# A change to a kernel

A Trainium2 kernel in Tile. Each change is traced through the code before it is run; then its result is given, and at the end why.

## The inputs

From the reference program:

~~~python
kernel_name = 'mk_flamingo_gated_d1_seqx_r8_ee8ec2'
~~~

The reference program's inputs, by name, type and shape:

~~~text
x: float32 [32, 128, 128]
ctx_1024: float32 [32, 128, 128]
g_xattn: float32 [1]
g_ffn: float32 [1]
L0_xattn_Wqkv: float32 [128, 384]
L0_xattn_bqkv: float32 [384]
L0_xattn_Wqkv_aux: float32 [128, 384]
L0_xattn_bqkv_aux: float32 [384]
L0_xattn_Wo: float32 [128, 128]
L0_xattn_bo: float32 [128]
L0_xattn_g: float32 [16]
L0_ffn_gate_w: float32 [64, 128]
L0_ffn_gate_bias: float32 [64]
L0_ffn_We_gate: float32 [64, 128, 64]
L0_ffn_We_up: float32 [64, 128, 64]
L0_ffn_We_down: float32 [64, 64, 128]
L0_ffn_Ws_gate: float32 [128, 64]
L0_ffn_Ws_up: float32 [128, 64]
L0_ffn_Ws_down: float32 [64, 128]
~~~

## The kernel

This version passes the check below.

~~~python
import math
from contextlib import ExitStack
import concourse.bass as bass
import concourse.tile as tile
from concourse import mybir
from concourse.bass import ts
from concourse.masks import make_identity
from concourse._compat import with_exitstack
F32 = mybir.dt.float32
AF = mybir.ActivationFunctionType
ALU = mybir.AluOpType
AX = mybir.AxisListType
PSUM = bass.MemoryType.PSUM
P = 128
H = 16
DH = 8
SLOT = 32
MX = 2 * DH
BG = 4
E = 64
F = 64
NPAIR = E // 2
PQ = 4
NG, TG, TOPK = 8, 4, 8
ROUTE_SCALE = 2.5
BIG = 3.0e38
EPS = 1e-5
@with_exitstack
def gated_block_kernel(
    ctx: ExitStack,
    tc: tile.TileContext,
    x: bass.AP,
    ctx_1024: bass.AP,
    g_xattn: bass.AP,
    g_ffn: bass.AP,
    Wqkv: bass.AP,
    bqkv: bass.AP,
    Wqkv_aux: bass.AP,
    bqkv_aux: bass.AP,
    Wo: bass.AP,
    bo: bass.AP,
    g_head: bass.AP,
    gate_w: bass.AP,
    gate_bias: bass.AP,
    We_gate: bass.AP,
    We_up: bass.AP,
    We_down: bass.AP,
    Ws_gate: bass.AP,
    Ws_up: bass.AP,
    Ws_down: bass.AP,
    out: bass.AP,
):
    nc = tc.nc
    B, S, D = x.shape
    NBLK = B // BG
    TB = BG * S
    const = ctx.enter_context(tc.tile_pool(name="const", bufs=1))
    keep = ctx.enter_context(tc.tile_pool(name="keep", bufs=1))
    dram = ctx.enter_context(tc.tile_pool(name="dram", bufs=1, space=bass.MemoryType.DRAM))
    ictx = ExitStack()
    init = ictx.enter_context(tc.tile_pool(name="init", bufs=1))
    x_sb = []
    for bg in range(NBLK):
        t = keep.tile([P, BG, D], F32, tag=f"x{bg}", name=f"x{bg}")
        x_sb.append(t)
        nc.sync.dma_start(out=t, in_=x[bg * BG : (bg + 1) * BG].rearrange("b t d -> t b d"))
    wqkv_sb = const.tile([P, 3 * D], F32, name="wqkv_sb")
    nc.scalar.dma_start(out=wqkv_sb, in_=Wqkv)
    wqkva_sb = const.tile([P, 3 * D], F32, name="wqkva_sb")
    nc.scalar.dma_start(out=wqkva_sb, in_=Wqkv_aux)
    wo_sb = const.tile([P, D], F32, name="wo_sb")
    for r in range(2):
        for g in range(4):
            p0, h0 = r * 64 + g * MX, g * SLOT + r * MX
            nc.scalar.dma_start(out=wo_sb[p0 : p0 + MX, :], in_=Wo[h0 : h0 + MX, :])
    gw_sb = init.tile([E, D], F32, name="gw_sb")
    nc.scalar.dma_start(out=gw_sb, in_=gate_w)
    brow = init.tile([1, 2, 3 * D], F32, name="brow")
    nc.scalar.dma_start(out=brow[:, 0, :], in_=bqkv.unsqueeze(0))
    nc.scalar.dma_start(out=brow[:, 1, :], in_=bqkv_aux.unsqueeze(0))
    def load_rows(src, n, name, pool=const):
        t = pool.tile([P, n], F32, name=name)
        nc.scalar.dma_start(out=t, in_=src.partition_broadcast(P))
        return t
    gx = load_rows(g_xattn, 1, "gx", init)
    gf = load_rows(g_ffn, 1, "gf", init)
    gh = load_rows(g_head, H, "gh", init)
    bv_bc = load_rows(bqkv[2 * D : 3 * D], D, "bv_bc", init)
    bva_bc = load_rows(bqkv_aux[2 * D : 3 * D], D, "bva_bc", init)
    bo_bc = load_rows(bo, D, "bo_bc", init)
    gb_bc = load_rows(gate_bias, E, "gb_bc")
    wg_sb = keep.tile([P, E, F], F32, name="wg_sb")
    wu_sb = keep.tile([P, E, F], F32, name="wu_sb")
    wd_sb = keep.tile([P, NPAIR, D], F32, name="wd_sb")
    wsg_sb = keep.tile([P, F], F32, name="wsg_sb")
    wsu_sb = keep.tile([P, F], F32, name="wsu_sb")
    wsd_sb = keep.tile([F, D], F32, name="wsd_sb")
    def load_expert_weights(step):
        e0, e1 = step * E // NBLK, (step + 1) * E // NBLK
        p0, p1 = e0 // 2, e1 // 2
        nc.gpsimd.dma_start(out=wg_sb[:, e0:e1, :], in_=We_gate[e0:e1].rearrange("e d f -> d e f"))
        nc.gpsimd.dma_start(out=wu_sb[:, e0:e1, :], in_=We_up[e0:e1].rearrange("e d f -> d e f"))
        nc.gpsimd.dma_start(
            out=wd_sb[:, p0:p1, :],
            in_=We_down[e0:e1].rearrange("(p e) f d -> (e f) p d", e=2),
        )
        if step == 0:
            nc.gpsimd.dma_start(out=wsg_sb, in_=Ws_gate)
            nc.gpsimd.dma_start(out=wsu_sb, in_=Ws_up)
            nc.gpsimd.dma_start(out=wsd_sb, in_=Ws_down)
    ident = const.tile([P, P], F32, name="ident")
    make_identity(nc, ident)
    one = init.tile([1, 1], F32, name="one")
    nc.gpsimd.memset(one, 1.0)
    eps_t = const.tile([P, 1], F32, name="eps_t")
    nc.gpsimd.memset(eps_t, EPS)
    mhalf = const.tile([P, BG], F32, name="mhalf")
    nc.gpsimd.memset(mhalf, -0.5)
    lower = const.tile([P, NG, NG], F32, name="lower")
    nc.gpsimd.memset(lower, 1.0)
    nc.gpsimd.affine_select(
        out=lower,
        in_=lower,
        compare_op=ALU.is_gt,
        fill=0.0,
        base=0,
        pattern=[[1, NG], [-1, NG]],
        channel_multiplier=0,
    )
    tgx = const.tile([P, 1], F32, name="tgx")
    nc.scalar.activation(tgx, gx, AF.Tanh)
    tgf = const.tile([P, 1], F32, name="tgf")
    nc.scalar.activation(tgf, gf, AF.Tanh)
    gcoef = init.tile([P, 2, H], F32, name="gcoef")
    nc.scalar.activation(gcoef[:, 1, :], gh, AF.Sigmoid)
    nc.vector.tensor_scalar(gcoef[:, 0, :], gcoef[:, 1, :], -1.0, 1.0, ALU.mult, ALU.add)
    wv_sb = const.tile([P, 2, D], F32, name="wv_sb")
    for kind, w in enumerate((wqkv_sb, wqkva_sb)):
        nc.vector.tensor_tensor(
            wv_sb[:, kind].rearrange("p (h e) -> p h e", e=DH),
            w[:, 2 * D : 3 * D].rearrange("p (h e) -> p h e", e=DH),
            gcoef[:, kind, :].unsqueeze(2).to_broadcast([P, H, DH]),
            ALU.mult,
        )
    nc.vector.tensor_scalar(wo_sb, wo_sb, tgx, None, ALU.mult)
    cv = init.tile([P, 2, 2, 4, MX], F32, name="cv")
    for kind, bias in enumerate((bv_bc, bva_bc)):
        for r in range(2):
            nc.vector.tensor_tensor(
                cv[:, kind, r].rearrange("p g (j e) -> p g j e", e=DH),
                bias.rearrange("p (g r j e) -> p r g j e", r=2, j=2, e=DH)[:, r],
                gcoef[:, kind, :]
                .rearrange("p (g r j) -> p r g j", r=2, j=2)[:, r]
                .unsqueeze(3)
                .to_broadcast([P, 4, 2, DH]),
                ALU.mult,
            )
    cvs = init.tile([P, D], F32, name="cvs")
    nc.vector.tensor_tensor(
        cvs,
        cv[:, 0].rearrange("p r g e -> p (r g e)"),
        cv[:, 1].rearrange("p r g e -> p (r g e)"),
        ALU.add,
    )
    wpad = const.tile([P, 3, 2, 4, SLOT], F32, name="wpad")
    nc.gpsimd.memset(wpad, 0.0)
    bpad = init.tile([1, 3, 2, 4, SLOT], F32, name="bpad")
    nc.gpsimd.memset(bpad, 0.0)
    nc.gpsimd.memset(bpad[:, 1:3, :, :, MX : MX + 1], 1.0)
    for n, (w, br, off) in enumerate(((wqkv_sb, 0, 0), (wqkv_sb, 0, D), (wqkva_sb, 1, D))):
        nc.vector.tensor_copy(
            wpad[:, n, :, :, 0:MX],
            w[:, off : off + D].rearrange("p (g r e) -> p r g e", r=2, e=MX),
        )
        nc.vector.tensor_copy(
            bpad[:, n, :, :, 0:MX],
            brow[:, br, off : off + D].rearrange("p (g r e) -> p r g e", r=2, e=MX),
        )
    blk = init.tile([P, H, DH], F32, name="blk")
    nc.gpsimd.memset(blk, 1.0)
    for base, step, mult in ((0, -DH, 1), (DH - 1, DH, -1)):
        nc.gpsimd.affine_select(
            out=blk,
            in_=blk,
            compare_op=ALU.is_ge,
            fill=0.0,
            base=base,
            pattern=[[step, H], [0, DH]],
            channel_multiplier=mult,
        )
    mask = const.tile([P, 4], F32, name="mask")
    nc.vector.tensor_reduce(
        mask, blk[:, :, 0].rearrange("p (g j) -> p j g", j=4), AX.X, ALU.add
    )
    bcol = const.tile([P, 3, 2], F32, name="bcol")
    gwT = const.tile([P, E], F32, name="gwT")
    tgbo = const.tile([P, D], F32, name="tgbo")
    with tc.tile_pool(name="ps_init", bufs=1, space=PSUM) as psi:
        bps = psi.tile([P, 6], F32, name="bps")
        for n in range(3):
            for r in range(2):
                nc.tensor.matmul(
                    bps[:, n * 2 + r : n * 2 + r + 1],
                    bpad[:, n, r].rearrange("p g e -> p (g e)"),
                    one,
                    start=True,
                    stop=True,
                )
        nc.vector.tensor_copy(bcol.rearrange("p n r -> p (n r)"), bps)
        gps = psi.tile([P, E], F32, name="gps")
        nc.tensor.transpose(gps, gw_sb, ident[:E, :E])
        nc.vector.tensor_copy(gwT, gps)
        cps = psi.tile([P, D], F32, name="cps")
        nc.tensor.transpose(cps, cvs, ident)
        cvT = init.tile([P, D], F32, name="cvT")
        nc.vector.tensor_copy(cvT, cps)
        bops = psi.tile([P, D], F32, name="bops")
        nc.tensor.matmul(bops, cvT, wo_sb, start=True, stop=True)
        nc.vector.scalar_tensor_tensor(tgbo, bo_bc, tgx, bops, ALU.mult, ALU.add)
    ictx.close()
    def ln_stats(pool, src, mv):
        st = pool.tile([P, nc.vector.BN_STATS_DIM], F32, tag="bnst", name="bnst", bufs=4)
        nc.vector.bn_stats(st, src)
        nc.vector.bn_aggr(mv, st)
    def ln_rstd(mv, rstd):
        nc.scalar.activation(rstd, mv[:, :, 1], AF.Sqrt, bias=eps_t)
        nc.vector.reciprocal(rstd, rstd)
    mv2 = [keep.tile([P, BG, 2], F32, tag=f"mv2_{i}", name=f"mv2_{i}") for i in range(NBLK)]
    rs2 = [keep.tile([P, BG], F32, tag=f"rs2_{i}", name=f"rs2_{i}") for i in range(NBLK)]
    with ExitStack() as actx:
        fix = actx.enter_context(tc.tile_pool(name="fix", bufs=1))
        lp = actx.enter_context(tc.tile_pool(name="lp", bufs=2))
        work = actx.enter_context(tc.tile_pool(name="work", bufs=2))
        ps_s = actx.enter_context(tc.tile_pool(name="ps_s", bufs=3, space=PSUM))
        ps_m = actx.enter_context(tc.tile_pool(name="ps_m", bufs=2, space=PSUM))
        vpads = [
            [fix.tile([P, BG, 4, 4, SLOT], F32, tag=f"v{n}_{kind}", name=f"v{n}_{kind}") for kind in range(2)]
            for n in range(2)
        ]
        for pair in vpads:
            for t in pair:
                nc.gpsimd.memset(t, 0.0)
                tv = t.rearrange("p i g (r j) e -> p (i g r) j e", j=2)
                for j in range(2):
                    nc.gpsimd.memset(tv[:, :, j, MX + j : MX + j + 1], 1.0)
        nmpads = [fix.tile([P, 4, 4, SLOT], F32, tag=f"nm{n}", name=f"nm{n}") for n in range(3)]
        for t in nmpads:
            nc.gpsimd.memset(t, 0.0)
        def bank(name):
            return ps_m.tile([P, 512], F32, tag="m", name=name)
        def banks(name):
            return ps_s.tile([P, 2, 512], F32, tag="s", name=name)
        groups = {}
        halves = {}
        def prepare(bg):
            ctx_sb = lp.tile([P, BG, D], F32, tag="ctx", name=f"ctx{bg}")
            nc.sync.dma_start(
                out=ctx_sb, in_=ctx_1024[bg * BG : (bg + 1) * BG].rearrange("b t d -> t b d")
            )
            load_expert_weights(bg)
            mv = lp.tile([P, BG, 2], F32, tag="mv", name=f"mv{bg}")
            rs = lp.tile([P, BG], F32, tag="rs", name=f"rs{bg}")
            for i in range(BG):
                ln_stats(work, x_sb[bg][:, i, :], mv[:, i, :])
                if i == 1:
                    yield
            nc.gpsimd.tensor_scalar(rs, mv[:, :, 1], EPS, None, ALU.add)
            nc.gpsimd.tensor_tensor(rs, rs, mhalf, ALU.pow)
            xn = lp.tile([P, BG, D], F32, tag="xn", name=f"xn{bg}", bufs=1)
            for i in range(BG):
                nc.gpsimd.tensor_scalar(
                    xn[:, i, :],
                    x_sb[bg][:, i, :],
                    mv[:, i, 0:1],
                    rs[:, i : i + 1],
                    ALU.subtract,
                    ALU.mult,
                )
            yield
            tp = banks(f"tp{bg}")
            for n, src in enumerate((xn, ctx_sb)):
                for i in range(BG):
                    nc.tensor.transpose(tp[:, n, ts(i, P)], src[:, i, :], ident)
            srcT = lp.tile([P, 2, TB], F32, tag="srcT", name=f"srcT{bg}", bufs=1)
            nc.scalar.copy(srcT, tp)
            nc.gpsimd.tensor_tensor(
                x_sb[bg], x_sb[bg], tgbo.unsqueeze(1).to_broadcast([P, BG, D]), ALU.add
            )
            yield
            qkk = [
                lp.tile([P, 2, TB], F32, tag=f"qk{n}", name=f"qk{bg}_{n}") for n in range(3)
            ]
            for n, kind in enumerate((0, 0, 1)):
                pp = banks(f"pp{bg}_{n}")
                for r in range(2):
                    nc.tensor.matmul(
                        pp[:, r],
                        wpad[:, n, r].rearrange("p g e -> p (g e)"),
                        srcT[:, kind],
                        start=True,
                        stop=True,
                    )
                    nc.scalar.activation(
                        qkk[n][:, r], pp[:, r], AF.Identity, bias=bcol[:, n, r : r + 1]
                    )
                yield
            vs = vpads[bg % 2]
            vp = banks(f"vp{bg}")
            for kind in range(2):
                for i in range(BG):
                    nc.tensor.matmul(
                        vp[:, kind, ts(i, D)],
                        srcT[:, kind, ts(i, P)],
                        wv_sb[:, kind],
                        start=True,
                        stop=True,
                    )
                v4 = vp[:, kind].rearrange("p (ig r j e) -> p ig r j e", r=2, j=2, e=DH)
                o4 = vs[kind].rearrange("p i g (r j) e -> p (i g) r j e", j=2)
                for j in range(2):
                    nc.scalar.copy(
                        o4[:, :, :, j, j * DH : (j + 1) * DH], v4[:, :, :, j, :]
                    )
                yield
            groups[bg] = (qkk[0], (qkk[1], qkk[2]), vs)
            for h in range(2):
                t = [lp.tile([P, 2, 2, 2 * S], F32, tag=f"bd{n}", name=f"bd{bg}_{h}_{n}") for n in range(3)]
                for n in (1, 0, 2):
                    for j in range(2):
                        nc.gpsimd.tensor_scalar(
                            t[n][:, :, j, :],
                            qkk[n][:, :, ts(h, 2 * S)],
                            mask[:, j : j + 1],
                            None,
                            ALU.mult,
                        )
                    if h == 0 or n == 2:
                        yield
                halves[2 * bg + h] = t
        def unit_parts(u):
            b, kind = divmod(u, 2)
            bg, i = divmod(b, BG)
            q, ks, vs = groups[bg]
            bd = halves[b // 2]
            return b, kind, i, q, ks[kind], vs[kind], bd[0], bd[1 + kind]
        nm_of = {}
        def scores_max(u, gp):
            b, kind, i, q, k, v, qbd, kbd = unit_parts(u)
            nm = nmpads[u % 3]
            sp = ps_s.tile([P, 2, 4, S], F32, tag="s", name=f"sp{u}_{gp}")
            for r in range(2):
                for gg in range(2):
                    p0 = (2 * gp + gg) * SLOT
                    nc.tensor.matmul(
                        sp[:, gg, 2 * r : 2 * r + 2, :],
                        q[p0 : p0 + MX, r, ts(i, S)],
                        kbd[p0 : p0 + MX, r, :, ts(i % 2, S)],
                        start=True,
                        stop=True,
                    )
            nc.vector.tensor_reduce(
                nm[:, :, 2 * gp : 2 * gp + 2, MX].rearrange("p b g -> p g b"),
                sp,
                AX.X,
                ALU.max,
                negate=True,
            )
            nm_of[u] = nm
        qa_of = {}
        def queries(u):
            b, kind, i, q, k, v, qbd, kbd = unit_parts(u)
            nm = nm_of.pop(u)
            nt = bank(f"nt{u}")
            for n in range(4):
                nc.tensor.transpose(
                    nt[:, ts(n, S)], nm[:, n].rearrange("p g e -> p (g e)"), ident
                )
            qa = work.tile([P, 2, 2, S], F32, tag="qa", name=f"qa{u}")
            nc.vector.tensor_tensor(
                qa,
                nt.rearrange("p (r j s) -> p r j s", r=2, j=2),
                qbd[:, :, :, ts(i % 2, S)],
                ALU.add,
            )
            qa_of[u] = qa
        p_of = {}
        def softmax(u):
            b, kind, i, q, k, v, qbd, kbd = unit_parts(u)
            qa = qa_of.pop(u)
            pt = work.tile([P, 4, 4, S], F32, tag="pt", name=f"pt{u}")
            for gp in range(2):
                sp = ps_s.tile([P, 2, 4, S], F32, tag="s", name=f"st{u}_{gp}")
                for r in range(2):
                    for gg in range(2):
                        p0 = (2 * gp + gg) * SLOT
                        nc.tensor.matmul(
                            sp[:, gg, 2 * r : 2 * r + 2, :],
                            k[p0 : p0 + MX + 1, r, ts(i, S)],
                            qa[p0 : p0 + MX + 1, r],
                            start=True,
                            stop=True,
                        )
                nc.scalar.activation(
                    pt[:, 2 * gp : 2 * gp + 2], sp, AF.Exp, scale=1.0 / math.sqrt(DH)
                )
            p_of[u] = pt
        op_of = {}
        def values(u):
            b, kind, i, q, k, v, qbd, kbd = unit_parts(u)
            pt = p_of.pop(u)
            if kind == 0:
                op_of[b] = bank(f"op{b}")
            op = op_of[b].rearrange("p (k r s) -> p k r s", k=2, r=2)
            for r in range(2):
                for j in range(2):
                    for g in range(4):
                        nc.tensor.matmul(
                            op[g * SLOT : (g + 1) * SLOT, kind, r],
                            v[:, i, g, 2 * r + j, :],
                            pt[:, g, 2 * r + j, :],
                            start=j == 0,
                            stop=j == 1,
                        )
            if kind == 0:
                return
            osb = work.tile([P, 4, S], F32, tag="osb", name=f"osb{b}")
            nc.scalar.copy(osb.rearrange("p n s -> p (n s)"), op_of.pop(b))
            return osb
        def divide(b, osb):
            ot = bank(f"ot{b}")
            for n in range(4):
                nc.tensor.transpose(ot[:, ts(n, S)], osb[:, n, :], ident)
            oh = ot.rearrange("p (n e) -> p n e", e=SLOT)
            rd = work.tile([P, H, 2], F32, tag="rd", name=f"rd{b}")
            nc.vector.reciprocal(rd, oh[:, :, MX : MX + 2])
            at = work.tile([P, H, 2, DH], F32, tag="at", name=f"at{b}")
            nc.vector.tensor_tensor(
                at,
                oh[:, :, 0:MX].rearrange("p n (j e) -> p n j e", e=DH),
                rd.unsqueeze(3).to_broadcast([P, H, 2, DH]),
                ALU.mult,
            )
            mix = work.tile([P, D], F32, tag="mix", name=f"mix{b}")
            af = at.rearrange("p n j e -> p (n j e)")
            nc.gpsimd.tensor_tensor(mix, af[:, 0:D], af[:, D : 2 * D], ALU.add)
            return mix
        def project(b, mix):
            bg, i = divmod(b, BG)
            mt = bank(f"mt{b}")
            nc.tensor.transpose(mt[:, 0:S], mix, ident)
            msb = work.tile([P, S], F32, tag="msb", name=f"msb{b}")
            nc.scalar.copy(msb, mt[:, 0:S])
            yp = bank(f"yp{b}")
            nc.tensor.matmul(yp[:, 0:D], msb, wo_sb, start=True, stop=True)
            nc.vector.tensor_tensor(
                x_sb[bg][:, i, :], yp[:, 0:D], x_sb[bg][:, i, :], ALU.add
            )
            ln_stats(work, x_sb[bg][:, i, :], mv2[bg][:, i, :])
        for _ in prepare(0):
            pass
        NU = 2 * B
        steps = iter(())
        got, mixed = None, None
        for u in range(NU + 4):
            if u % (2 * BG) == 0 and u // (2 * BG) + 1 < NBLK:
                for _ in steps:
                    pass
                steps = prepare(u // (2 * BG) + 1)
            if u < NU:
                scores_max(u, 0)
            if 0 <= u - 1 < NU:
                queries(u - 1)
            if u < NU:
                scores_max(u, 1)
            if mixed is not None:
                project(*mixed)
                mixed = None
            if got is not None:
                mixed = (got[0], divide(*got))
                got = None
            next(steps, None)
            if 0 <= u - 1 < NU:
                softmax(u - 1)
            next(steps, None)
            if 0 <= u - 2 < NU:
                osb = values(u - 2)
                if osb is not None:
                    got = ((u - 2) // 2, osb)
            if u % (2 * BG) == 2 * BG - 1:
                for _ in steps:
                    pass
        assert got is None
        if mixed is not None:
            project(*mixed)
    with ExitStack() as mctx:
        fix = mctx.enter_context(tc.tile_pool(name="mfix", bufs=1))
        rt = mctx.enter_context(tc.tile_pool(name="rt", bufs=2))
        cwp = mctx.enter_context(tc.tile_pool(name="cwp", bufs=3))
        hp = mctx.enter_context(tc.tile_pool(name="hp", bufs=3))
        ps_g = mctx.enter_context(tc.tile_pool(name="ps_g", bufs=2, space=PSUM))
        ps_u = mctx.enter_context(tc.tile_pool(name="ps_u", bufs=3, space=PSUM))
        ps_y = mctx.enter_context(tc.tile_pool(name="ps_y", bufs=1, space=PSUM))
        ps_m = mctx.enter_context(tc.tile_pool(name="ps_m2", bufs=2, space=PSUM))
        def bank(name):
            return ps_m.tile([P, 512], F32, tag="m", name=name)
        for t in range(NBLK):
            ln_rstd(mv2[t], rs2[t])
        xT, scores = [], []
        for t in range(NBLK):
            xn = rt.tile([P, BG, D], F32, tag="xn2", name=f"xn2_{t}")
            for i in range(BG):
                nc.vector.tensor_scalar(
                    xn[:, i, :],
                    x_sb[t][:, i, :],
                    mv2[t][:, i, 0:1],
                    rs2[t][:, i : i + 1],
                    ALU.subtract,
                    ALU.mult,
                )
            tp = bank(f"xtp{t}")
            for i in range(BG):
                nc.tensor.transpose(tp[:, ts(i, P)], xn[:, i, :], ident)
            xt = fix.tile([P, TB], F32, tag=f"xT{t}", name=f"xT{t}")
            nc.vector.tensor_copy(xt, tp)
            lg = bank(f"lg{t}")
            for i in range(BG):
                nc.tensor.matmul(lg[:, ts(i, E)], xt[:, ts(i, P)], gwT, start=True, stop=True)
            sc = fix.tile([P, BG, E], F32, tag=f"sc{t}", name=f"sc{t}")
            nc.scalar.activation(sc.rearrange("p t e -> p (t e)"), lg[:, 0 : BG * E], AF.Sigmoid)
            xT.append(xt)
            scores.append(sc)
        w_dram = [
            dram.tile([E, TB], F32, tag=f"wd{t}", name=f"w_dram{t}") for t in range(NBLK)
        ]
        V = nc.vector
        def route(t):
            def new(shape, tag):
                return rt.tile([P, *shape], F32, tag=tag, name=f"{tag}_{t}")
            s = scores[t]
            sb = new([BG, E], "sb")
            V.tensor_tensor(sb, s, gb_bc.unsqueeze(1).to_broadcast([P, BG, E]), ALU.add)
            v = sb.rearrange("p t (g m) -> p (t g) m", g=NG)
            G = BG * NG
            hi, lo = new([G, 4], "hi4"), new([G, 4], "lo4")
            V.tensor_tensor(hi, v[:, :, 0:4], v[:, :, 4:8], ALU.max)
            V.tensor_tensor(lo, v[:, :, 0:4], v[:, :, 4:8], ALU.min)
            yield
            for m in (2, 1):
                h2, l2, mn = new([G, m], f"hi{m}"), new([G, m], f"lo{m}"), new([G, m], f"mn{m}")
                V.tensor_tensor(mn, hi[:, :, 0:m], hi[:, :, m : 2 * m], ALU.min)
                V.tensor_tensor(l2, lo[:, :, 0:m], lo[:, :, m : 2 * m], ALU.max)
                V.tensor_tensor(h2, hi[:, :, 0:m], hi[:, :, m : 2 * m], ALU.max)
                V.tensor_tensor(l2, l2, mn, ALU.max)
                hi, lo = h2, l2
                yield
            gs = new([BG, NG], "gs")
            V.tensor_tensor(
                gs.rearrange("p t g -> p (t g)"), hi[:, :, 0], lo[:, :, 0], ALU.add
            )
            other = gs.unsqueeze(2).to_broadcast([P, BG, NG, NG])
            own = gs.unsqueeze(3).to_broadcast([P, BG, NG, NG])
            gt, eq = new([BG, NG, NG], "gt"), new([BG, NG, NG], "eq")
            V.tensor_tensor(gt, other, own, ALU.is_gt)
            V.tensor_tensor(eq, other, own, ALU.is_equal)
            yield
            V.tensor_tensor(
                eq, eq, lower.unsqueeze(1).to_broadcast([P, BG, NG, NG]), ALU.mult
            )
            V.tensor_tensor(gt, gt, eq, ALU.add)
            yield
            gm = new([G], "gm")
            V.tensor_reduce(gm, gt.rearrange("p t i j -> p (t i) j"), AX.X, ALU.add)
            V.tensor_scalar(gm, gm, float(TG), None, ALU.is_lt)
            pen = new([G], "pen")
            V.tensor_scalar(pen, gm, BIG, -BIG, ALU.mult, ALU.add)
            yield
            mk = new([BG, E], "mk")
            mkg = mk.rearrange("p t (g m) -> p (t g) m", g=NG)
            V.tensor_tensor(mkg, v, gm.unsqueeze(2).to_broadcast([P, G, E // NG]), ALU.mult)
            V.tensor_tensor(mkg, mkg, pen.unsqueeze(2).to_broadcast([P, G, E // NG]), ALU.add)
            yield
            rp = new([BG, E], "rp")
            for i in range(BG):
                top = rt.tile([P, TOPK], F32, tag="top", name=f"top{t}_{i}", bufs=4)
                V.max(top, mk[:, i, :])
                V.match_replace(rp[:, i, :], top, mk[:, i, :], -3.3e38)
                if i % 2:
                    yield
            tw = new([BG, E], "tw")
            V.tensor_tensor(tw, rp, mk, ALU.not_equal)
            V.tensor_tensor(tw, tw, s, ALU.mult)
            yield
            den = new([BG], "den")
            V.tensor_reduce(den, tw, AX.X, ALU.add)
            V.tensor_scalar(den, den, 1e-20, None, ALU.add)
            V.reciprocal(den, den)
            V.tensor_tensor(tw, tw, den.unsqueeze(2).to_broadcast([P, BG, E]), ALU.mult)
            V.tensor_scalar(tw, tw, ROUTE_SCALE, None, ALU.mult)
            yield
            wp = bank(f"wp{t}")
            for i in range(BG):
                nc.tensor.transpose(wp[0:E, ts(i, P)], tw[:, i, :], ident)
            wT = rt.tile([E, TB], F32, tag="wT", name=f"wT{t}")
            nc.scalar.copy(wT, wp[0:E, :])
            nc.sync.dma_start(out=w_dram[t], in_=wT)
        def load_weights(t, n):
            cw = cwp.tile([P, PQ, TB], F32, tag="cw", name=f"cw{t}_{n}")
            rows = w_dram[t].rearrange("(n p e) t -> n e p t", p=PQ, e=2)
            for e in range(2):
                nc.sync.dma_start(
                    out=cw[e * F : (e + 1) * F], in_=rows[n, e].partition_broadcast(F)
                )
            return cw
        def down(t, yp, n, h):
            nc.tensor.matmul(
                yp,
                wd_sb[:, n, :] if n < NPAIR else wsd_sb,
                h if n < NPAIR else h[0:F],
                start=n == 0,
                stop=n == NPAIR,
            )
        def finish(t, yp):
            ysb = hp.tile([P, TB], F32, tag="ysb", name=f"ysb{t}", bufs=2)
            nc.scalar.activation(ysb, yp, AF.Identity, scale=tgf)
            yt = bank(f"yt{t}")
            for i in range(BG):
                nc.tensor.transpose(yt[:, ts(i, P)], ysb[:, ts(i, P)], ident)
            osb = hp.tile([P, BG, D], F32, tag="osb2", name=f"osb2_{t}", bufs=2)
            nc.vector.tensor_tensor(
                osb.rearrange("p t d -> p (t d)"),
                yt,
                x_sb[t].rearrange("p t d -> p (t d)"),
                ALU.add,
            )
            nc.sync.dma_start(
                out=out[t * BG : (t + 1) * BG].rearrange("b t d -> t b d"), in_=osb
            )
        for _ in route(0):
            pass
        LAG = 2
        waiting = []
        cws = {}
        for t in range(NBLK):
            yp = ps_y.tile([P, TB], F32, tag="y", name=f"y{t}")
            steps = route(t + 1) if t + 1 < NBLK else iter(())
            for n in range(NPAIR + 1):
                m = P if n < NPAIR else F
                if n < NPAIR and n % PQ == 0:
                    cws[n // PQ] = load_weights(t, n // PQ)
                gp = ps_g.tile([P, TB], F32, tag="g", name=f"g{t}_{n}")
                up = ps_u.tile([P, TB], F32, tag="u", name=f"u{t}_{n}")
                for dst, wr, ws in ((gp, wg_sb, wsg_sb), (up, wu_sb, wsu_sb)):
                    lhsT = (
                        wr[:, 2 * n : 2 * n + 2, :].rearrange("p e f -> p (e f)")
                        if n < NPAIR
                        else ws
                    )
                    nc.tensor.matmul(dst[0:m], lhsT, xT[t], start=True, stop=True)
                sg = hp.tile([P, TB], F32, tag="sg", name=f"sg{t}_{n}")
                nc.scalar.activation(sg[0:m], gp[0:m], AF.Silu)
                if n < NPAIR:
                    sw = hp.tile([P, TB], F32, tag="sw", name=f"sw{t}_{n}")
                    nc.gpsimd.tensor_tensor(sw, sg, cws[n // PQ][:, n % PQ, :], ALU.mult)
                else:
                    sw = sg
                h = hp.tile([P, TB], F32, tag="h", name=f"h{t}_{n}")
                nc.vector.tensor_tensor(h[0:m], up[0:m], sw[0:m], ALU.mult)
                waiting.append((t, yp, n, h))
                if len(waiting) > LAG:
                    done = waiting.pop(0)
                    down(*done)
                    if done[2] == NPAIR:
                        finish(done[0], done[1])
                next(steps, None)
            for _ in steps:
                pass
        for done in waiting:
            down(*done)
        finish(done[0], done[1])
_INS = [
    "x",
    "ctx_1024",
    "g_xattn",
    "g_ffn",
    "L0_xattn_Wqkv",
    "L0_xattn_bqkv",
    "L0_xattn_Wqkv_aux",
    "L0_xattn_bqkv_aux",
    "L0_xattn_Wo",
    "L0_xattn_bo",
    "L0_xattn_g",
    "L0_ffn_gate_w",
    "L0_ffn_gate_bias",
    "L0_ffn_We_gate",
    "L0_ffn_We_up",
    "L0_ffn_We_down",
    "L0_ffn_Ws_gate",
    "L0_ffn_Ws_up",
    "L0_ffn_Ws_down",
]
_OUTS = [((32, 128, 128), "float32")]
def kernel(**inputs):
    import numpy as _np
    import concourse.bacc as _bacc
    import concourse.tile as _tile
    from concourse import mybir as _mybir
    from concourse.bass_utils import run_bass_kernel_spmd as _run
    nc = _bacc.Bacc("TRN2", target_bir_lowering=False, num_devices=1)
    arrays, args = {}, []
    for name in _INS:
        a = _np.ascontiguousarray(inputs[name])
        arrays[f"in_{name}_dram"] = a
        args.append(
            nc.dram_tensor(
                f"in_{name}_dram", a.shape, _mybir.dt.from_np(a.dtype), kind="ExternalInput"
            ).ap()
        )
    for i, (shape, dtype) in enumerate(_OUTS):
        dt = _mybir.dt.from_np(_np.dtype(dtype))
        args.append(nc.dram_tensor(f"out_{i}_dram", shape, dt, kind="ExternalOutput").ap())
    with _tile.TileContext(nc) as tc:
        gated_block_kernel(tc, *args)
    r = _run(nc, [arrays], core_ids=[0])
    got = tuple(r.results[0][f"out_{i}_dram"] for i in range(len(_OUTS)))
    return got[0]
~~~

## The check

Each version is built for the chip and then run in the instruction-level simulator with its race detector on. The run must end, and the outputs must be finite and agree with the reference within bounds. A version can fail by a data race, a semaphore race, a deadlock, NaN or inf, wrong values, a read of memory that it has not written, or a refusal by the build. The simulator fills memory that was never written with NaN and refuses most reads of bytes that still belong to an earlier tile. Tile gives a tile its slot at its first write; tiles of one tag take their slots in the order in which the code first writes them, while other ready work may be reordered; a deadlock over slots is found when the kernel is built.

## Change 1, to the kernel above

~~~diff
--- before.py
+++ after.py
@@ -277,45 +277,63 @@
                     ALU.mult,
                 )
             yield
-            tp = banks(f"tp{bg}")
+            srcT = lp.tile([P, 2, TB], F32, tag="srcT", name=f"srcT{bg}", bufs=1)
             for n, src in enumerate((xn, ctx_sb)):
+                tp = bank(f"tp{bg}_{n}")
                 for i in range(BG):
-                    nc.tensor.transpose(tp[:, n, ts(i, P)], src[:, i, :], ident)
-            srcT = lp.tile([P, 2, TB], F32, tag="srcT", name=f"srcT{bg}", bufs=1)
-            nc.scalar.copy(srcT, tp)
-            nc.gpsimd.tensor_tensor(
-                x_sb[bg], x_sb[bg], tgbo.unsqueeze(1).to_broadcast([P, BG, D]), ALU.add
-            )
-            yield
+                    nc.tensor.transpose(tp[:, ts(i, P)], src[:, i, :], ident)
+                nc.scalar.copy(srcT[:, n], tp)
+                if n == 0:
+                    nc.gpsimd.tensor_tensor(
+                        x_sb[bg], x_sb[bg], tgbo.unsqueeze(1).to_broadcast([P, BG, D]), ALU.add
+                    )
+                yield
             qkk = [
                 lp.tile([P, 2, TB], F32, tag=f"qk{n}", name=f"qk{bg}_{n}") for n in range(3)
             ]
+            bds = [
+                [
+                    lp.tile([P, 2, 2, 2 * S], F32, tag=f"bd{n}", name=f"bd{bg}_{h}_{n}")
+                    for n in range(3)
+                ]
+                for h in range(2)
+            ]
+            def block_diagonal(h, n, r):
+                for j in range(2):
+                    nc.gpsimd.tensor_scalar(
+                        bds[h][n][:, r, j, :],
+                        qkk[n][:, r, ts(h, 2 * S)],
+                        mask[:, j : j + 1],
+                        None,
+                        ALU.mult,
+                    )
             for n, kind in enumerate((0, 0, 1)):
-                pp = banks(f"pp{bg}_{n}")
                 for r in range(2):
+                    pp = bank(f"pp{bg}_{n}_{r}")
                     nc.tensor.matmul(
-                        pp[:, r],
+                        pp,
                         wpad[:, n, r].rearrange("p g e -> p (g e)"),
                         srcT[:, kind],
                         start=True,
                         stop=True,
                     )
                     nc.scalar.activation(
-                        qkk[n][:, r], pp[:, r], AF.Identity, bias=bcol[:, n, r : r + 1]
-                    )
-                yield
+                        qkk[n][:, r], pp, AF.Identity, bias=bcol[:, n, r : r + 1]
+                    )
+                    block_diagonal(0, n, r)
+                    yield
             vs = vpads[bg % 2]
-            vp = banks(f"vp{bg}")
             for kind in range(2):
+                vp = bank(f"vp{bg}_{kind}")
                 for i in range(BG):
                     nc.tensor.matmul(
-                        vp[:, kind, ts(i, D)],
+                        vp[:, ts(i, D)],
                         srcT[:, kind, ts(i, P)],
                         wv_sb[:, kind],
                         start=True,
                         stop=True,
                     )
-                v4 = vp[:, kind].rearrange("p (ig r j e) -> p ig r j e", r=2, j=2, e=DH)
+                v4 = vp.rearrange("p (ig r j e) -> p ig r j e", r=2, j=2, e=DH)
                 o4 = vs[kind].rearrange("p i g (r j) e -> p (i g) r j e", j=2)
                 for j in range(2):
                     nc.scalar.copy(
@@ -323,20 +341,12 @@
                     )
                 yield
             groups[bg] = (qkk[0], (qkk[1], qkk[2]), vs)
-            for h in range(2):
-                t = [lp.tile([P, 2, 2, 2 * S], F32, tag=f"bd{n}", name=f"bd{bg}_{h}_{n}") for n in range(3)]
-                for n in (1, 0, 2):
-                    for j in range(2):
-                        nc.gpsimd.tensor_scalar(
-                            t[n][:, :, j, :],
-                            qkk[n][:, :, ts(h, 2 * S)],
-                            mask[:, j : j + 1],
-                            None,
-                            ALU.mult,
-                        )
-                    if h == 0 or n == 2:
-                        yield
-                halves[2 * bg + h] = t
+            halves[2 * bg] = bds[0]
+            halves[2 * bg + 1] = bds[1]
+            for n in range(3):
+                for r in range(2):
+                    block_diagonal(1, n, r)
+                yield
         def unit_parts(u):
             b, kind = divmod(u, 2)
             bg, i = divmod(b, BG)
@@ -344,27 +354,28 @@
             bd = halves[b // 2]
             return b, kind, i, q, ks[kind], vs[kind], bd[0], bd[1 + kind]
         nm_of = {}
-        def scores_max(u, gp):
+        def scores_max(u):
             b, kind, i, q, k, v, qbd, kbd = unit_parts(u)
             nm = nmpads[u % 3]
-            sp = ps_s.tile([P, 2, 4, S], F32, tag="s", name=f"sp{u}_{gp}")
+            sp = [banks(f"sp{u}_{gp}").rearrange("p g (n s) -> p g n s", s=S) for gp in range(2)]
             for r in range(2):
-                for gg in range(2):
-                    p0 = (2 * gp + gg) * SLOT
+                for g in range(4):
+                    p0 = g * SLOT
                     nc.tensor.matmul(
-                        sp[:, gg, 2 * r : 2 * r + 2, :],
+                        sp[g // 2][:, g % 2, 2 * r : 2 * r + 2, :],
                         q[p0 : p0 + MX, r, ts(i, S)],
                         kbd[p0 : p0 + MX, r, :, ts(i % 2, S)],
                         start=True,
                         stop=True,
                     )
-            nc.vector.tensor_reduce(
-                nm[:, :, 2 * gp : 2 * gp + 2, MX].rearrange("p b g -> p g b"),
-                sp,
-                AX.X,
-                ALU.max,
-                negate=True,
-            )
+            for gp in range(2):
+                nc.vector.tensor_reduce(
+                    nm[:, :, 2 * gp : 2 * gp + 2, MX].rearrange("p b g -> p g b"),
+                    sp[gp],
+                    AX.X,
+                    ALU.max,
+                    negate=True,
+                )
             nm_of[u] = nm
         qa_of = {}
         def queries(u):
@@ -388,44 +399,41 @@
             b, kind, i, q, k, v, qbd, kbd = unit_parts(u)
             qa = qa_of.pop(u)
             pt = work.tile([P, 4, 4, S], F32, tag="pt", name=f"pt{u}")
+            st = [banks(f"st{u}_{gp}").rearrange("p g (n s) -> p g n s", s=S) for gp in range(2)]
+            for r in range(2):
+                for g in range(4):
+                    p0 = g * SLOT
+                    nc.tensor.matmul(
+                        st[g // 2][:, g % 2, 2 * r : 2 * r + 2, :],
+                        k[p0 : p0 + MX + 1, r, ts(i, S)],
+                        qa[p0 : p0 + MX + 1, r],
+                        start=True,
+                        stop=True,
+                    )
             for gp in range(2):
-                sp = ps_s.tile([P, 2, 4, S], F32, tag="s", name=f"st{u}_{gp}")
-                for r in range(2):
-                    for gg in range(2):
-                        p0 = (2 * gp + gg) * SLOT
-                        nc.tensor.matmul(
-                            sp[:, gg, 2 * r : 2 * r + 2, :],
-                            k[p0 : p0 + MX + 1, r, ts(i, S)],
-                            qa[p0 : p0 + MX + 1, r],
-                            start=True,
-                            stop=True,
-                        )
                 nc.scalar.activation(
-                    pt[:, 2 * gp : 2 * gp + 2], sp, AF.Exp, scale=1.0 / math.sqrt(DH)
+                    pt[:, 2 * gp : 2 * gp + 2], st[gp], AF.Exp, scale=1.0 / math.sqrt(DH)
                 )
             p_of[u] = pt
-        op_of = {}
+        osb_of = {}
         def values(u):
             b, kind, i, q, k, v, qbd, kbd = unit_parts(u)
             pt = p_of.pop(u)
-            if kind == 0:
-                op_of[b] = bank(f"op{b}")
-            op = op_of[b].rearrange("p (k r s) -> p k r s", k=2, r=2)
+            op = bank(f"op{u}").rearrange("p (n s) -> p n s", s=S)
             for r in range(2):
                 for j in range(2):
                     for g in range(4):
                         nc.tensor.matmul(
-                            op[g * SLOT : (g + 1) * SLOT, kind, r],
+                            op[g * SLOT : (g + 1) * SLOT, r],
                             v[:, i, g, 2 * r + j, :],
                             pt[:, g, 2 * r + j, :],
                             start=j == 0,
                             stop=j == 1,
                         )
             if kind == 0:
-                return
-            osb = work.tile([P, 4, S], F32, tag="osb", name=f"osb{b}")
-            nc.scalar.copy(osb.rearrange("p n s -> p (n s)"), op_of.pop(b))
-            return osb
+                osb_of[b] = work.tile([P, 4, S], F32, tag="osb", name=f"osb{b}")
+            nc.scalar.copy(osb_of[b][:, 2 * kind : 2 * kind + 2, :], op[:, 0:2])
+            return osb_of.pop(b) if kind else None
         def divide(b, osb):
             ot = bank(f"ot{b}")
             for n in range(4):
@@ -463,15 +471,11 @@
         got, mixed = None, None
         for u in range(NU + 4):
             if u % (2 * BG) == 0 and u // (2 * BG) + 1 < NBLK:
-                for _ in steps:
-                    pass
                 steps = prepare(u // (2 * BG) + 1)
-            if u < NU:
-                scores_max(u, 0)
             if 0 <= u - 1 < NU:
                 queries(u - 1)
             if u < NU:
-                scores_max(u, 1)
+                scores_max(u)
             if mixed is not None:
                 project(*mixed)
                 mixed = None
~~~

### Trace

1. Diff in order.
- `tp` goes from one two-bank tile of tag "s" to two one-bank tiles of tag "m". `srcT` is filled by halves, and the `tgbo` add follows n == 0.
- `bds` makes both halves' `bd{n}` tiles up front. `block_diagonal(h, n, r)` writes one r at a time on GpSimd.
- `pp` becomes six "m" banks, with `block_diagonal(0, n, r)` and a yield after each. `vp` becomes two "m" banks.
- The tail sets `halves` and writes half 1 in three steps.
- `scores_max` takes two "s" tiles and covers all g. `softmax` does likewise.
- `values` takes one "m" bank per unit and copies into half of `osb`.
- The main loop drops a drain and runs `queries(u - 1)` before `scores_max(u)`.

2. PSUM space. Tag "s" has 3 slots of 2 banks and "m" has 2 slots of 1 bank: 6 + 2 = 8 banks, as before. No SBUF tile changes shape or bufs.

3. `tp`. Four [128,128] transposes fill 512 columns of one bank, and `nc.scalar.copy(srcT[:, n], tp)` moves [128,512] to [128,512]. `srcT` has bufs=1, so the first copy waits for the previous block's `vp` and `pp` matmuls, which stand earlier in the code and earlier in the "m" order. The `tgbo` add overwrites `x_sb[bg]` after the `xn` subtractions and the statistics that read it, both traced earlier, and before any `project` of that block. Nothing is lost there.

4. `pp` and `vp`. Each `pp` is a full [128,512] matmul output with start and stop, read by one ACTIVATE into `qkk[n][:, r]`. Each `vp` holds 4 × 128 columns, all written, and `v4` splits 512 as 16·2·2·8. `vs` is the pad set last read by `values` for the preceding block but one, whose final call is in trip 1 of the current block; these copies are traced around trip 5.

5. `block_diagonal` coverage. `bds[h][n][:, r, j, :]` is [128,256] and `qkk[n][:, r, ts(h, 2 * S)]` is [128,256]. Both j and both r are written for h = 0 (in the `pp` loop, right after the ACTIVATE that makes that r) and for h = 1 (in the tail). The scalar is a [128,1] fp32 column and everything is in SBUF, which GpSimd reaches. No element of a `bd` tile stays unwritten.

6. Could the earlier first write of half 0 deadlock over `bd{n}` slots? Each tag has 2 slots, holding half 0 and half 1 of block bg while bg+1 is prepared. Counting yields: 1 in the statistics, 1 after `xn`, 2 for `tp`, 6 for `pp`, 2 for `vp`, 3 in the tail, 15 in all. Two `next` calls per trip give 16 by the eighth trip. The `pp` steps are calls 5 to 10, so the first half 0 write is traced in trip 2, while old half 0 is still read by `scores_max(3)` in trip 3 and `queries(3)` in trip 4. The write must wait for those readers.

7. Do those readers depend on the waiting write? `queries(3)` needs an "m" bank behind the `pp` banks of trips 2 and 3. Those banks are released by `nc.scalar.activation(qkk[n][:, r], pp, ...)`, which needs a `qk{n}` slot and not `bd`. That slot belongs to block bg-1, last read by its `softmax` of unit 7 in trip 0. The last-made GpSimd product needed in the "m" chain before `nt` of unit 3 is `mix` of the previous block's last b, made in `divide` in trip 2 ahead of the `next` calls. So the chain has no cycle, even were GpSimd kept in code order.

8. Half 1 of bg+1 is written in calls 13 to 15, trips 6 and 7, and waits for `queries(7)` at the head of the next block. That call stands before any further GpSimd need, and `project` in trip 7 uses the `mix` made in trip 6 before call 13. This order closes the question for half 1 as well.

9. Generator completion. The removed drain stood at `u % 8 == 0`; the retained `if u % (2 * BG) == 2 * BG - 1:` drain empties `steps` at the end of the preceding trip, and `prepare(0)` is drained before the loop. `groups` and `halves` therefore exist before unit 8. At u = 64 no new block starts, since 8 + 1 < 8 is false.

10. `scores_max` banks. g = 0..3 go to sp[0] bank 0, sp[0] bank 1, sp[1] bank 0, sp[1] bank 1. The Trainium skill's PSUM page says writes from different row tiles into one bank collide; here each bank sees only one p0, for r = 0 and 1 at columns 0–255 and 256–511. All eight matmuls are single start/stop writes, so clearing bits harms nothing. The reduce reads [128,2,4,128] into the [p,g,b] view of `nm`. `softmax` uses the same map with 17 rows, inside one 32-row tile.

11. Could two live "s" tiles starve? `sp(u,1)` may have to wait for a `softmax` tile of the previous trip, released by an Exp into `pt`. That `pt` slot (2 of them) is freed by an earlier `values`, whose "m" bank precedes in order. With three slots, each pair fits and no holder needs the later pair.

12. `queries(u - 1)` before `scores_max(u)`. `nm_of[u-1]` was set last trip. `nmpads[u % 3]` differs from that of u-1, and its next overwrite is three units on.

13. `values`. `op` is [128,4,128]; r uses indices 0 and 1. Per quadrant the sequence is r0 start, r0 add, r1 start, r1 add. Starting r1 clears the bank's bits only after r0's sum is finished, so r0 keeps its data. All four quadrants are written over columns 0–255, and `op[:, 0:2]` reads just those.

14. `osb`. Kind 0 writes indices 0–1 and kind 1 writes 2–3, the former k·2 + r order. `osb_of.pop(b) if kind else None` hands the tile on at kind 1, and the caller's `(u - 2) // 2` equals b. Two slots suffice: `divide(b)` in trip 2b+4 is traced before the second copy of b+1. The last, b = 31, is copied at u = 65, divided at 66, projected at 67, within NU + 4 = 68 trips.

15. Weighing. No access is found unordered, unwritten or illegal, and every sum keeps its terms. The riskiest new access is the early first write of `bds[0]`, two trips ahead of old half 0's last read; it is closed because `pp` is released by the ACTIVATE into `qkk`, independent of `bds`. The forecast is that the version builds, ends and agrees with the reference.

Verdict before the run: it passes the check (chance of passing: 91 in 100).

### Result

The version passed the check. It also gave the right result on a Trainium2 chip.

## Why change 1 passed

A near version failed with a data race:

~~~text
PsumBankConflict: PSUM bank conflict (core 0): PE WRITE(sp0_0_356) and the earlier PE WRITE(sp0_0_356) both use PSUM bank 0, partitions 0-31, and nothing orders them: the earlier instruction is PE instruction #32 and engine PE is only synchronized with PE instructions through #23. PSUM collision: two Tensor Engine matmuls from different row tiles (stationary operands at SBUF partitions 0 and 32, tiling mode 32x128) write the same PSUM bank quadrant (partitions 0-127 and 0-127) without ordering. The PE array runs different row tiles of one tiling mode concurrently; on trn2 this is NRT error 1004 (PSUM_COLLISION) at 4 or more fp32 columns per matmul and silently wrong sums at 1-2 columns.
[cut]
~~~

From that version to this one (the hunks that bear on the fault; 3 others are left out):

~~~diff
--- before.py
+++ after.py
@@ -358,10 +358,10 @@
             b, kind, i, q, k, v, qbd, kbd = unit_parts(u)
             nm = nmpads[u % 3]
+            sp = [banks(f"sp{u}_{gp}").rearrange("p g (n s) -> p g n s", s=S) for gp in range(2)]
             for r in range(2):
-                sp = banks(f"sp{u}_{r}").rearrange("p a (b s) -> p (a b) s", s=2 * S)
                 for g in range(4):
                     p0 = g * SLOT
                     nc.tensor.matmul(
-                        sp[:, g],
+                        sp[g // 2][:, g % 2, 2 * r : 2 * r + 2, :],
                         q[p0 : p0 + MX, r, ts(i, S)],
                         kbd[p0 : p0 + MX, r, :, ts(i % 2, S)],
@@ -398,11 +399,11 @@
             b, kind, i, q, k, v, qbd, kbd = unit_parts(u)
             qa = qa_of.pop(u)
-            pt = work.tile([P, 2, 4, 2, S], F32, tag="pt", name=f"pt{u}")
+            pt = work.tile([P, 4, 4, S], F32, tag="pt", name=f"pt{u}")
+            st = [banks(f"st{u}_{gp}").rearrange("p g (n s) -> p g n s", s=S) for gp in range(2)]
             for r in range(2):
-                st = banks(f"st{u}_{r}").rearrange("p a (b s) -> p (a b) s", s=2 * S)
                 for g in range(4):
                     p0 = g * SLOT
                     nc.tensor.matmul(
-                        st[:, g],
+                        st[g // 2][:, g % 2, 2 * r : 2 * r + 2, :],
                         k[p0 : p0 + MX + 1, r, ts(i, S)],
                         qa[p0 : p0 + MX + 1, r],
~~~

The easiest break was a PSUM bank shared by two row tiles. The q/k rows of group g start at `p0 = g * SLOT`, so g = 0..3 are row tiles 0, 32, 64, 96.

The near version allocated one two-bank tile per r and wrote `sp[:, g]`, each 2·S = 256 fp32 columns, 1 KiB. Thus g = 0 and 1 shared the first 2 KiB bank and g = 2 and 3 the second. The message fits: both writes go to `sp0_0_356`, from SBUF partitions 0 and 32, in bank 0, with nothing ordering them.

This version writes `sp[g // 2][:, g % 2, 2 * r : 2 * r + 2, :]`. The four groups get four different banks; r = 0 and 1 fill columns 0–255 and 256–511 of the same bank from one row tile. `softmax` had the same sharing in `st[:, g]` and has the same cure; the printed part of the message does not name that site. The kernel before the change was protected by `sp[:, gg, ...]`, also one bank per group.

The deciding rule stands in the message and in the Trainium skill's PSUM page: different row tiles must not write one bank × quadrant at once. Within one tile Tile gives two TensorE instructions queue order only, so it does not repair this. Error 1004 on a chip is the rule's statement; no chip run of the near version is shown.

The trace in hindsight. The forecast was right. Step 10 decided it: it maps the four groups to four banks and cites the row-tile rule. Recounted, 6 + 2 PSUM banks, 15 yields, `bd` writes from call 5 in trip 2, and the last projection at u = 67 all hold. The passing build settles the slot-order doubts of steps 6, 7, 8 and 11; the simulator's values agree with steps 5, 13 and 14. Step 15 ranks the early `bds` write as riskiest, while the near run shows the bank mapping of step 10 was the sharper edge.

To carry over. When a change regroups matmuls whose operands start at different 32-row partitions, count output bytes per group and check that no two row tiles of one tiling mode write one 2 KiB PSUM bank and quadrant without ordering, since within one tile Tile leaves TensorE writes in queue order only.
